# Running maxima of the gated FFN taken with accumulating tensor_scalar passes

A Trainium2 kernel in raw Bass, reviewed for correctness before it was run.

## The reference

~~~python
import numpy as np
import jax
import jax.numpy as jnp
def _softmax(x, axis=-1):
    return jax.nn.softmax(x, axis=axis)
def _gelu(x):
    return jax.nn.gelu(x, approximate=True)
def _silu(x):
    return jax.nn.silu(x)
def _sigmoid(x):
    return jax.nn.sigmoid(x)
def _layernorm(x, axis=-1, eps=1e-05):
    m = jnp.mean(x, axis=axis, keepdims=True)
    v = jnp.var(x, axis=axis, keepdims=True)
    return (x - m) / jnp.sqrt(v + eps)
def _scatter_add(tgt, idx, src, axis=0):
    return tgt.at[idx].add(src)
def _segment_sum(src, seg, n):
    return jax.ops.segment_sum(src, seg, n)
kernel_name = 'mk_xattn_ffn_d2_seqx_r4_a03c29'
def setup_inputs(seed: int=0):
    np.random.seed(seed)
    _w = jnp.asarray
    def _rec_inputs():
        import jax
        import jax.numpy as jnp
        _rk = jax.random.key(seed)
        x = -0.0005207 + 1.001 * jax.random.normal(jax.random.fold_in(_rk, 1), (32, 128, 256), jnp.float32)
        _lenS = 128 - jax.random.randint(jax.random.fold_in(_rk, 7), (32,), 0, max(1, 128 // 4) + 1, jnp.int32)
        _lenS2 = 128 - jax.random.randint(jax.random.fold_in(_rk, 8), (32,), 0, max(1, 128 // 4) + 1, jnp.int32)
        _ctx_1024P = jax.random.normal(jax.random.fold_in(_rk, 11), (32, 16, 256), jnp.float32)
        _ctx_1024c = jax.random.dirichlet(jax.random.fold_in(_rk, 511), 0.3 * jnp.ones((16,), jnp.float32), (32, 128))
        _ctx_1024t = jnp.einsum('bsk,bkd->bsd', _ctx_1024c, _ctx_1024P)
        _ctx_1024t = _ctx_1024t * jax.lax.rsqrt(jnp.mean(jnp.square(_ctx_1024t)) + 1e-12) * 0.953939
        ctx_1024 = -0.000514642 + 1.00011 * (_ctx_1024t + 0.3 * jax.random.normal(jax.random.fold_in(_rk, 611), (32, 128, 256), jnp.float32))
        _validS = jnp.arange(128)[None, :] < _lenS[:, None]
        _validS2 = jnp.arange(128)[None, :] < _lenS2[:, None]
        _causal = jnp.tril(jnp.ones((128, 128), dtype=bool))
        mask_1x1xSxS2_ik1 = jnp.where(jnp.broadcast_to(_validS2[0:1, None, None, :], (1, 1, 128, 128)), 1, 0).astype(jnp.int32)
        return (x, ctx_1024, mask_1x1xSxS2_ik1)
    x, ctx_1024, mask_1x1xSxS2_ik1 = _rec_inputs()
    def _L0_xattn_setup():
        import jax, jax.numpy as jnp
        import numpy as np
        D_MODEL = 256
        FFN = 1024
        E = 8
        K = 2
        B, S = (4, 128)
        key = jax.random.key(seed)
        ks = jax.random.split(key, 8)
        scale_in = 1.0 / np.sqrt(D_MODEL)
        scale_ffn = 1.0 / np.sqrt(FFN)
        return {'x': jax.random.normal(ks[0], (B, S, D_MODEL), jnp.float32), 'context': jax.random.normal(ks[1], (B, S, D_MODEL), jnp.float32), 'Wg': jax.random.normal(ks[2], (D_MODEL, E), jnp.float32) * scale_in, 'bg': jnp.zeros((E,), jnp.float32), 'W1': jax.random.normal(ks[3], (E, D_MODEL, FFN), jnp.float32) * scale_in, 'b1': jnp.zeros((E, FFN), jnp.float32), 'W2': jax.random.normal(ks[4], (E, FFN, D_MODEL), jnp.float32) * scale_ffn, 'b2': jnp.zeros((E, D_MODEL), jnp.float32)}
    _L0_xattn_all = _L0_xattn_setup()
    _L0_xattn_in = {k: v for k, v in _L0_xattn_all.items() if k in ('Wg', 'bg', 'W1', 'b1', 'W2', 'b2')}
    del _L0_xattn_all
    def _L0_ffn_setup():
        import jax, jax.numpy as jnp
        import numpy as np
        key = jax.random.key(seed)
        ks = jax.random.split(key, 5)
        B, Sq, M, E, H = (4, 512, 256, 8, 1024)
        x = jax.random.normal(ks[0], (B, Sq, M), dtype=jnp.float32)
        wg = jax.random.normal(ks[1], (M, E), dtype=jnp.float32) * (1.0 / np.sqrt(M))
        w1 = jax.random.normal(ks[2], (E, M, H), dtype=jnp.float32) * (1.0 / np.sqrt(M))
        b1 = jnp.zeros((E, H), dtype=jnp.float32)
        w2 = jax.random.normal(ks[3], (E, H, M), dtype=jnp.float32) * (1.0 / np.sqrt(H))
        b2 = jnp.zeros((E, M), dtype=jnp.float32)
        return {'x': x, 'wg': wg, 'w1': w1, 'b1': b1, 'w2': w2, 'b2': b2}
    _L0_ffn_all = _L0_ffn_setup()
    _L0_ffn_in = {k: v for k, v in _L0_ffn_all.items() if k in ('wg', 'w1', 'b1', 'w2', 'b2')}
    del _L0_ffn_all
    def _L1_xattn_setup():
        import jax, jax.numpy as jnp
        import numpy as np
        D_MODEL = 256
        H = 16
        D_K = D_MODEL // H
        key = jax.random.key(seed)
        ks = jax.random.split(key, 12)
        B, S = (2, 512)
        inp = {'q': jax.random.normal(ks[0], (B, S, D_MODEL), jnp.float32), 'k': jax.random.normal(ks[1], (B, S, D_MODEL), jnp.float32), 'v': jax.random.normal(ks[2], (B, S, D_MODEL), jnp.float32), 'mask': jax.random.randint(ks[3], (1, 1, S, S), 0, 2, jnp.int32)}
        s = 1.0 / np.sqrt(D_MODEL)
        inp['wq_w'] = jax.random.normal(ks[4], (D_MODEL, D_MODEL), jnp.float32) * s
        inp['wq_b'] = jnp.zeros((D_MODEL,), jnp.float32)
        inp['wk_w'] = jax.random.normal(ks[5], (D_MODEL, D_MODEL), jnp.float32) * s
        inp['wk_b'] = jnp.zeros((D_MODEL,), jnp.float32)
        inp['wv_w'] = jax.random.normal(ks[6], (D_MODEL, D_MODEL), jnp.float32) * s
        inp['wv_b'] = jnp.zeros((D_MODEL,), jnp.float32)
        inp['wo_w'] = jax.random.normal(ks[7], (D_MODEL, D_MODEL), jnp.float32) * s
        inp['wo_b'] = jnp.zeros((D_MODEL,), jnp.float32)
        return inp
    _L1_xattn_all = _L1_xattn_setup()
    _L1_xattn_in = {k: v for k, v in _L1_xattn_all.items() if k in ('wq_w', 'wq_b', 'wk_w', 'wk_b', 'wv_w', 'wv_b', 'wo_w', 'wo_b')}
    del _L1_xattn_all
    def _L1_ffn_setup():
        import jax, jax.numpy as jnp
        import numpy as np
        BLOCK = 32
        W_BITS = 4
        ACT_BITS = 16
        def act_qdq(x):
            qmax = 2.0 ** (ACT_BITS - 1) - 1.0
            scale = jnp.maximum(jnp.max(jnp.abs(x)) / qmax, 1e-12)
            return jnp.clip(jnp.round(x / scale), -qmax - 1.0, qmax) * scale
        def fixed_qdq_u16(x):
            scale = 1.0 / 65536.0
            return jnp.clip(jnp.round(x / scale), 0.0, 65535.0) * scale
        def lpbq_dequant(w):
            O, I = w.shape
            qmax = 2.0 ** (W_BITS - 1) - 1.0
            wb = w.reshape(O, I // BLOCK, BLOCK)
            s = jnp.maximum(jnp.max(jnp.abs(wb), axis=-1, keepdims=True) / qmax, 1e-12)
            wq = jnp.clip(jnp.round(wb / s), -qmax - 1.0, qmax) * s
            return wq.reshape(O, I)
        key = jax.random.key(seed)
        k1, k2, k3, k4 = jax.random.split(key, 4)
        B, S, H, I = (2, 1024, 256, 768)
        x = jax.random.normal(k1, (B, S, H), jnp.float32)
        w_gate = jax.random.normal(k2, (I, H), jnp.float32) * 0.02
        w_up = jax.random.normal(k3, (I, H), jnp.float32) * 0.02
        w_down = jax.random.normal(k4, (H, I), jnp.float32) * 0.02
        return {'x': x, 'w_gate': w_gate, 'w_up': w_up, 'w_down': w_down}
    _L1_ffn_all = _L1_ffn_setup()
    _L1_ffn_in = {k: v for k, v in _L1_ffn_all.items() if k in ('w_gate', 'w_up', 'w_down')}
    del _L1_ffn_all
    return {'x': x, 'ctx_1024': ctx_1024, 'mask_1x1xSxS2_ik1': mask_1x1xSxS2_ik1, 'L0_xattn_Wg': _L0_xattn_in['Wg'], 'L0_xattn_bg': _L0_xattn_in['bg'], 'L0_xattn_W1': _L0_xattn_in['W1'], 'L0_xattn_b1': _L0_xattn_in['b1'], 'L0_xattn_W2': _L0_xattn_in['W2'], 'L0_xattn_b2': _L0_xattn_in['b2'], 'L0_ffn_wg': _L0_ffn_in['wg'], 'L0_ffn_w1': _L0_ffn_in['w1'], 'L0_ffn_b1': _L0_ffn_in['b1'], 'L0_ffn_w2': _L0_ffn_in['w2'], 'L0_ffn_b2': _L0_ffn_in['b2'], 'L1_xattn_wq_w': _L1_xattn_in['wq_w'], 'L1_xattn_wq_b': _L1_xattn_in['wq_b'], 'L1_xattn_wk_w': _L1_xattn_in['wk_w'], 'L1_xattn_wk_b': _L1_xattn_in['wk_b'], 'L1_xattn_wv_w': _L1_xattn_in['wv_w'], 'L1_xattn_wv_b': _L1_xattn_in['wv_b'], 'L1_xattn_wo_w': _L1_xattn_in['wo_w'], 'L1_xattn_wo_b': _L1_xattn_in['wo_b'], 'L1_ffn_w_gate': _L1_ffn_in['w_gate'], 'L1_ffn_w_up': _L1_ffn_in['w_up'], 'L1_ffn_w_down': _L1_ffn_in['w_down']}
def reference(x, ctx_1024, mask_1x1xSxS2_ik1, L0_xattn_Wg, L0_xattn_bg, L0_xattn_W1, L0_xattn_b1, L0_xattn_W2, L0_xattn_b2, L0_ffn_wg, L0_ffn_w1, L0_ffn_b1, L0_ffn_w2, L0_ffn_b2, L1_xattn_wq_w, L1_xattn_wq_b, L1_xattn_wk_w, L1_xattn_wk_b, L1_xattn_wv_w, L1_xattn_wv_b, L1_xattn_wo_w, L1_xattn_wo_b, L1_ffn_w_gate, L1_ffn_w_up, L1_ffn_w_down):
    import jax
    import jax.numpy as jnp
    def _L0_xattn_ref(x, context, Wg, bg, W1, b1, W2, b2):
        import jax, jax.numpy as jnp
        import numpy as np
        D_MODEL = 256
        FFN = 1024
        E = 8
        K = 2
        B, S = (4, 128)
        logits = jnp.einsum('bsd,de->bse', context, Wg) + bg
        scores_topk, idx_topk = jax.lax.top_k(logits, K)
        weights = jax.nn.softmax(scores_topk, axis=-1)
        combine = jnp.sum(jax.nn.one_hot(idx_topk, E, dtype=weights.dtype) * weights[..., None], axis=-2)
        h = jax.nn.relu(jnp.einsum('bsd,edf->bsef', x, W1) + b1)
        y = jnp.einsum('bsef,efd->bsed', h, W2) + b2
        out = jnp.einsum('bsed,bse->bsd', y, combine)
        return out
    def _L0_ffn_ref(x, wg, w1, b1, w2, b2):
        import jax, jax.numpy as jnp
        import numpy as np
        B, Sq, M = x.shape
        E = wg.shape[1]
        S = B * Sq
        C = S // E
        xt = x.reshape(S, M)
        gates = jax.nn.softmax(xt @ wg, axis=-1)
        expert_idx = jnp.argmax(gates, axis=-1)
        mask1 = jax.nn.one_hot(expert_idx, E, dtype=xt.dtype)
        locations = jnp.cumsum(mask1, axis=0) - 1.0
        pos = jnp.sum(locations * mask1, axis=1).astype(jnp.int32)
        keep = (pos < C).astype(xt.dtype)
        gate_val = jnp.sum(gates * mask1, axis=1) * keep
        slot = expert_idx.astype(jnp.int32) * C + jnp.clip(pos, 0, C - 1)
        disp = jnp.zeros((E * C, M), dtype=xt.dtype).at[slot].add(xt * keep[:, None])
        disp = disp.reshape(E, C, M)
        h = jax.nn.relu(jnp.einsum('ecm,emh->ech', disp, w1) + b1[:, None, :])
        eo = jnp.einsum('ech,ehm->ecm', h, w2) + b2[:, None, :]
        out = eo.reshape(E * C, M)[slot] * gate_val[:, None]
        return out.reshape(B, Sq, M)
    def _L1_xattn_ref(q, k, v, mask, wq_w, wq_b, wk_w, wk_b, wv_w, wv_b, wo_w, wo_b):
        import jax, jax.numpy as jnp
        import numpy as np
        D_MODEL = 256
        H = 16
        D_K = D_MODEL // H
        B, S, _ = q.shape
        def proj(x, w, b):
            y = x @ w.T + b
            return y.reshape(B, S, H, D_K).transpose(0, 2, 1, 3)
        Q = proj(q, wq_w, wq_b)
        K = proj(k, wk_w, wk_b)
        V = proj(v, wv_w, wv_b)
        scores = jnp.einsum('bhqd,bhkd->bhqk', Q, K) / jnp.sqrt(jnp.float32(D_K))
        scores = jnp.where(mask == 0, jnp.float32(1e-09), scores)
        attn = jax.nn.softmax(scores, axis=-1)
        out = jnp.einsum('bhqk,bhkd->bhqd', attn, V)
        out = out.transpose(0, 2, 1, 3).reshape(B, S, H * D_K)
        return out @ wo_w.T + wo_b
    def _L1_ffn_ref(x, w_gate, w_up, w_down):
        import jax, jax.numpy as jnp
        import numpy as np
        BLOCK = 32
        W_BITS = 4
        ACT_BITS = 16
        def act_qdq(x):
            qmax = 2.0 ** (ACT_BITS - 1) - 1.0
            scale = jnp.maximum(jnp.max(jnp.abs(x)) / qmax, 1e-12)
            return jnp.clip(jnp.round(x / scale), -qmax - 1.0, qmax) * scale
        def fixed_qdq_u16(x):
            scale = 1.0 / 65536.0
            return jnp.clip(jnp.round(x / scale), 0.0, 65535.0) * scale
        def lpbq_dequant(w):
            O, I = w.shape
            qmax = 2.0 ** (W_BITS - 1) - 1.0
            wb = w.reshape(O, I // BLOCK, BLOCK)
            s = jnp.maximum(jnp.max(jnp.abs(wb), axis=-1, keepdims=True) / qmax, 1e-12)
            wq = jnp.clip(jnp.round(wb / s), -qmax - 1.0, qmax) * s
            return wq.reshape(O, I)
        x = act_qdq(x)
        up = act_qdq(x @ lpbq_dequant(w_up).T)
        gate = act_qdq(x @ lpbq_dequant(w_gate).T)
        sig = fixed_qdq_u16(jax.nn.sigmoid(gate))
        gate = act_qdq(gate * sig)
        o = act_qdq(gate * up)
        return o @ lpbq_dequant(w_down).T
    x = x + _L0_xattn_ref(_layernorm(x, axis=-1), ctx_1024, L0_xattn_Wg, L0_xattn_bg, L0_xattn_W1, L0_xattn_b1, L0_xattn_W2, L0_xattn_b2)
    x = x + _L0_ffn_ref(_layernorm(x, axis=-1), L0_ffn_wg, L0_ffn_w1, L0_ffn_b1, L0_ffn_w2, L0_ffn_b2)
    x = x + _L1_xattn_ref(_layernorm(x, axis=-1), ctx_1024, ctx_1024, mask_1x1xSxS2_ik1, L1_xattn_wq_w, L1_xattn_wq_b, L1_xattn_wk_w, L1_xattn_wk_b, L1_xattn_wv_w, L1_xattn_wv_b, L1_xattn_wo_w, L1_xattn_wo_b)
    x = x + _L1_ffn_ref(_layernorm(x, axis=-1), L1_ffn_w_gate, L1_ffn_w_up, L1_ffn_w_down)
    return x
_drawn_inputs = setup_inputs
def setup_inputs(seed=0):
    import zlib
    import numpy as np
    out = dict(_drawn_inputs(seed))
    spreads = {'L0_xattn_bg': (0.0, 0.1),
     'L0_xattn_b1': (0.0, 0.1),
     'L0_xattn_b2': (0.0, 0.1),
     'L0_ffn_b1': (0.0, 0.372),
     'L0_ffn_b2': (0.0, 0.267),
     'L1_xattn_wq_b': (0.0, 0.405),
     'L1_xattn_wk_b': (0.0, 0.8),
     'L1_xattn_wv_b': (0.0, 0.1),
     'L1_xattn_wo_b': (0.0, 0.1)}
    factors = {}
    for name, (base, spread) in spreads.items():
        noise = np.random.default_rng([zlib.crc32(name.encode()), seed]).standard_normal(out[name].shape)
        drawn = base * np.exp(spread * noise) if base else spread * noise
        out[name] = jnp.asarray(drawn.astype(out[name].dtype))
    for name, factor in factors.items():
        out[name] = (out[name] * factor).astype(out[name].dtype)
    return out
~~~

## The kernel before

This version passed the check below.

Parts that the change does not touch are left out, as marked.

~~~python
import concourse.bass as bass
from concourse import mybir
from contextlib import ExitStack, contextmanager
F32 = mybir.dt.float32
F16 = mybir.dt.float16
I32 = mybir.dt.int32
I16 = mybir.dt.int16
U16 = mybir.dt.uint16
ALU = mybir.AluOpType
ACT = mybir.ActivationFunctionType
AX_X = mybir.AxisListType.X
P = 128
WEIGHT_SCALE = 64.0
ROUND = 1.5 * 2.0**23
EPS = 1e-05
@contextmanager
def stage_semaphores(nc, name):
    held = []
    def sem(n):
        held.append(nc.alloc_semaphore(name=f"{name}_{n}"))
        return held[-1]
    yield sem
    nc.clear_and_free_semaphores(held)
    nc.all_engine_barrier()
class Order:
    def __init__(self, engine, semaphore):
        self.engine, self.semaphore, self.count = engine, semaphore, 0
    def __call__(self, instruction):
        instruction.then_inc(self.semaphore, 1)
        self.count = self.count + 1
        self.engine.wait_ge(self.semaphore, self.count)
    def tick(self, instruction):
        instruction.then_inc(self.semaphore, 1)
        self.count = self.count + 1
# ... lines 35 to 43 left out
def staggered(engine, count, *steps):
    ahead, behind = max(d for _, d in steps), -min(d for _, d in steps)
    def pair(m):
        for p in range(2):
            for step, distance in steps:
                j = p + distance
                if not isinstance(m, int) or 0 <= 2 * m + j < count:
                    step(m + j // 2, j % 2)
    start, end = 1 + (behind + 1) // 2, (count - ahead) // 2
    for m in range(-((ahead + 1) // 2), start):
# ... lines 54 to 58 left out
def layernorm_scales(dve, order, x_all, stats, mean_var, var, rstd, rtmp, s_var, s_root):
    V = dve
    T = x_all.shape[1]
    for t in range(T):
        order.tick(V.bn_stats(stats[:, t, :], x_all[:, t, :]))
    order.wait()
    for t in range(T):
        order.tick(V.bn_aggr(mean_var[:, t, :], stats[:, t, :]))
    order.wait()
    V.tensor_scalar(var[:], mean_var[:, :, 1], EPS, None, ALU.add).then_inc(s_var, 1)
# ... lines 69 to 76 left out
def experts(nc, name, x, gate_source, wg, bg, w1, b1, w2, b2, x_sum, normed, choices, capacity):
    tokens, D = x.shape
    E = wg.shape[1]
    F = w1.shape[2]
    T, DC, FC = tokens // P, D // P, F // P
    R = 2 * P
    if capacity is None:
        NT = (choices * tokens + E * (R - 1)) // R
        NT += -NT % 4
    else:
        NT = E * capacity // R
    NS = 2 * NT
    CHUNK = 1024
    CPE = 2 * DC * F // CHUNK
    assert DC * F == FC * D and CPE == 4 and DC == 2 and FC == 8
    GC = 4
    GROUPS = T // GC
    with ExitStack() as ctx:
        sem = ctx.enter_context(stage_semaphores(nc, name))
        def sb(n, shape, dt):
            return ctx.enter_context(nc.sbuf_tensor(f"{name}_{n}", shape, dt))
        def pb(n, shape, dt):
            return ctx.enter_context(nc.psum_tensor(f"{name}_{n}", shape, dt))
# ... lines 100 to 111 left out
        AHEAD, EARLY = 4, 6
        xT_hi = [sb(f"xT_hi{p}", [P, DC, R], F16) for p in range(2)]
        xT_lo = [sb(f"xT_lo{p}", [P, DC, R], F16) for p in range(2)]
        DW = normed.shape[1]
        xg = [sb(f"xg{b}", [P, 2, DW], F32)[:] for b in range(AHEAD)]
        GN = GC * P
# ... lines 118 to 140 left out
        HALF = tokens // 2
# ... lines 142 to 197 left out
        M = NT // 2
        Q = NT // AHEAD
        HEAD = 2
# ... lines 201 to 248 left out
        def _(pool):
# ... lines 250 to 256 left out
            nc.gpsimd.affine_select(out=before[:], in_=before[:], compare_op=ALU.is_gt, fill=0.0, base=0,
                                    pattern=[[1, P]], channel_multiplier=-1).then_inc(s_const, 1)
            kw = dict(allow_small_or_imprecise_dtypes=True)
            nc.gpsimd.iota(expert_no[:], pattern=[[1, E]], base=0, channel_multiplier=0, **kw).then_inc(s_const, 1)
            nc.gpsimd.iota(lane_no[:], pattern=[[1, P]], base=0, channel_multiplier=0, **kw).then_inc(s_const, 1)
# ... lines 262 to 312 left out
        def _(pe):
# ... lines 314 to 317 left out
            if gate_source is None:
                for c in range(DC):
                    nc.tensor.matmul(lg[:, T * E:T * E + E], ones32[:], wg_sb[:, c, :], start=(c == 0), stop=(c == DC - 1), skip_group_check=True)
            def gate_transposes(g):
                if g % 2 == 0:
# ... lines 323 to 352 left out
            pairs = oh16[:].rearrange("p t e -> p (t e)")
            nc.tensor.matmul(h_ps[:, 0, 0:T * E], before[:], pairs, start=True, stop=True)
            nc.tensor.matmul(h_ps[:, 1, 0:T * E], ones[:], pairs, start=True, stop=True).then_inc(s_count, 1)
            table = h_ps[:, 2, 0:NS]
            for c in range(choices):
                pe.wait_ge(s_pick, c + 1)
                for t in range(T):
                    mm = nc.tensor.matmul(table, pick_lane[c][:, t, :], pick_tile[c][:, t, :], start=(c == 0 and t == 0),
                                          stop=(c == choices - 1 and t == T - 1), skip_group_check=True)
            mm.then_inc(s_picked, 1)
            def transpose_in(q, i):
# ... lines 364 to 391 left out
            def layer2(m, p, e, fc):
# ... lines 393 to 397 left out
                for k in range(2):
                    out = y_ps[p][:, k * D:(k + 1) * D]
                    rows = slice(k * P, (k + 1) * P)
                    nc.tensor.matmul(out, h_hi[p][:, fc, rows], hi, start=(fc == 0 and k == 0), stop=False, skip_group_check=True)
                    nc.tensor.matmul(out, h_hi[p][:, fc, rows], lo, start=False, stop=False, skip_group_check=True)
                    last = nc.tensor.matmul(out, h_lo[p][:, fc, rows], hi, start=False, stop=(fc == FC - 1), skip_group_check=True)
                if fc == FC - 1:
                    last.then_inc(s_l2[p], 1)
            def tiles(q, experts_split, more=True):
                first_tile = isinstance(q, int) and q == 0
                e_before = None if first_tile else expert(AHEAD * q - 1)
# ... lines 409 to 425 left out
            with pe.Fori(HEAD, Q - 1) as q:
                tiles(q, True)
            e = tiles(Q - 1, True, more=False)
            for fc in range(FC):
                layer2(M - 1, 1, e, fc)
# ... lines 431 to 511 left out
        def _(dve):
            V = nc.vector
            order = Order(dve, s_dve)
            for t in range(T):
                if t % (T // 4) == 0:
                    dve.wait_ge(s_x[t // (T // 4)], 16)
                order.tick(V.bn_stats(stats[:, t, :], x_all[:, t, :]))
            order.wait()
            for t in range(T):
                order.tick(V.bn_aggr(mean_var[:, t, :], stats[:, t, :]))
            order.wait()
            V.tensor_scalar(rtmp[:], mean_var[:, :, 1], EPS, None, ALU.add).then_inc(s_var, 1)
# ... lines 524 to 531 left out
            else:
                for t in range(T):
                    if t % GC == 0:
                        dve.wait_ge(s_tr, t // GC + 1)
                    order.tick(V.tensor_scalar(x_all[:, t, :], x_all[:, t, :], mean_var[:, t, 0:1], rstd[:, t:t + 1],
                                               ALU.subtract, ALU.mult))
                order.wait()
# ... lines 539 to 555 left out
            for c in range(choices):
                order(V.tensor_reduce(best[c][:], logits, AX_X, ALU.max))
                order(V.tensor_tensor(work, logits, by_expert(best[c][:]), ALU.is_lt))
                order(V.tensor_scalar(work, work, float(E), None, ALU.mult))
                order(V.tensor_tensor(work, work, of_expert(expert_no[:]), ALU.add))
                order(V.tensor_reduce(first[:], work, AX_X, ALU.min))
                order(V.tensor_tensor(onehot[c], of_expert(expert_no[:]), by_expert(first[:]), ALU.is_equal))
                if c + 1 < choices:
# ... lines 564 to 570 left out
            else:
# ... lines 572 to 575 left out
                dve.wait_ge(s_exp, 1)
                order(V.tensor_reduce(weight[0][:], work, AX_X, ALU.add))
                order(V.reciprocal(weight[0][:], weight[0][:]))
                V.tensor_tensor(by_token[:], onehot[0], by_expert(weight[0][:]), ALU.mult).then_inc(s_wts, 1)
# ... lines 580 to 582 left out
            for e in range(E):
                order.tick(V.tensor_tensor_scan(running[:, e, :], one_t[:], total[:, e, :], 0.0, ALU.mult, ALU.add))
            order.wait()
            if capacity is None:
                order(V.tensor_scalar(tiles_of[:], running[:, :, T - 1], 1 / R, (R - 1) / R - (0.5 - 0.5 / R), ALU.mult, ALU.add))
                order(V.tensor_scalar(tiles_of[:], tiles_of[:], ROUND, -ROUND, ALU.add, ALU.add))
                order(V.tensor_scalar(tiles_of[:], tiles_of[:], 1.0, None, ALU.max))
                order(V.tensor_tensor_scan(ends_of[:], one_t[:, 0:E], tiles_of[:], 0.0, ALU.mult, ALU.add))
                order(V.tensor_tensor(start_of[:], ends_of[:], tiles_of[:], ALU.subtract))
# ... lines 592 to 601 left out
            for c in range(choices):
                order(V.tensor_tensor(logits, work, onehot[c], ALU.mult))
                order(V.tensor_reduce(first[:], logits, AX_X, ALU.add))
                order(V.tensor_scalar(slot_div[c][:], first[:], 1 / P, -0.49609375, ALU.mult, ALU.add))
                order(V.tensor_scalar(slot_div[c][:], slot_div[c][:], ROUND, -ROUND, ALU.add, ALU.add))
# ... lines 607 to 619 left out
            for c in range(choices):
                if c == 1:
                    softmax_of_two()
                order.tick(V.tensor_tensor(pick_lane[c], lanes(P), by_lane(slot_mod[c][:], P), ALU.is_equal))
                order(V.tensor_tensor(pick_tile[c], lanes(NS), by_lane(slot_div[c][:], NS), ALU.is_equal))
                V.tensor_tensor(pick_tile[c], pick_tile[c], by_lane(token_v[:], NS), ALU.mult).then_inc(s_pick, 1)
# ... lines 626 to 679 left out
            with dve.Fori(HEAD, Q - 1) as q:
                tiles(q, True)
            for i in range(AHEAD):
                m, p, j = M - 2 + i // 2, i % 2, NT - AHEAD + i
# ... lines 684 to 692 left out
BLOCK = 32
WQMAX = 7.0
def attention(nc, name, x_all, out_stats, gate_rows, w_gate, x_sum, context, mask, wq, bq, wk, bk, wv, bv, wo, bo):
    B = x_all.shape[1]
    D = x_all.shape[2]
    DC = D // P
    H = 16
    DK = D // H
    HC = H // 2
    V1 = DK + 1
    QS = WEIGHT_SCALE * float(DK) ** 0.5
    assert D == 2 * P and DK == 16
    with ExitStack() as ctx:
        sem = ctx.enter_context(stage_semaphores(nc, name))
        def sb(n, shape, dt):
            return ctx.enter_context(nc.sbuf_tensor(f"{name}_{n}", shape, dt))
        def pb(n, shape, dt):
            return ctx.enter_context(nc.psum_tensor(f"{name}_{n}", shape, dt))
# ... lines 711 to 746 left out
        NB = gate_rows.shape[1] // BLOCK
# ... lines 748 to 750 left out
        S = pb("S", [P, 2, HC, P], F32)
# ... lines 752 to 773 left out
        M = B // 2
        QB = B // 4
        def slots(engine, slot, between=None):
            def run(group, i):
                def on(step, distance, *args):
                    j = i + distance
                    if isinstance(group, int) and not 0 <= 4 * group + j < B:
                        return
                    step(2 * group + j // 2, j % 2, j % 4, *args)
                slot(on)
            first, last_ = 1, B // 4 - 1
# ... lines 785 to 850 left out
        def _(pe):
# ... lines 852 to 900 left out
            def scores(m, p, i, r):
# ... lines 902 to 906 left out
                for c in range(HC):
                    mm = nc.tensor.matmul(S[:, r, c, :], qT[p][rows, c, :], kT[p][rows, c, :], start=True, stop=True)
                mm.then_inc(s_s[r][p], 1)
            def prob_transposes(m, p, i, r):
# ... lines 911 to 914 left out
            def value_products(m, p, i, r):
# ... lines 916 to 918 left out
                for c in range(HC):
                    h = r * HC + c
                    mm = nc.tensor.matmul(out_ps[:, h * V1:(h + 1) * V1], probT[:, h, :], v32[i][:, 2 * c + r, :],
                                          start=True, stop=True)
                if r == 1:
                    mm.then_inc(s_pv[p], 1)
# ... lines 925 to 952 left out
        def _(act):
            A = nc.scalar
# ... lines 955 to 1004 left out
        def _(dve):
            V = nc.vector
# ... lines 1007 to 1015 left out
            for src, dst in ((wT_hi, kvT_hi), (wT_lo, kvT_lo)):
                for i in range(2):
                    order.tick(V.tensor_copy(dst[:, :, i * D:(i + 1) * D], src[:, 1 + i]))
            order.tick(V.tensor_scalar(biases[:, 0, :], biases[:, 0, :], 1 / float(DK) ** 0.5, None, ALU.mult))
            order(V.tensor_scalar(masked[:], mask_sb[:], 0, None, ALU.is_equal))
            V.nop().then_inc(s_prep, 1)
            def statistics(q):
                dve.wait_ge(s_x[q], 16)
                for t in range(q * QB, (q + 1) * QB):
                    order.tick(V.bn_stats(stats[:, t, :], x_all[:, t, :]))
            def variances(tiles):
                order.wait()
                for t in range(tiles.start, tiles.stop):
                    order.tick(V.bn_aggr(mean_var[:, t, :], stats[:, t, :]))
                order.wait()
                V.tensor_scalar(var[:, tiles], mean_var[:, tiles, 1], EPS, None, ALU.add).then_inc(s_var, 1)
# ... lines 1032 to 1043 left out
            def between(n):
# ... lines 1045 to 1050 left out
                if n == 4 * (B // 4 - 1):
                    dve.wait_ge(s_gate, 16)
                    order(V.tensor_reduce(g_scale[:], gate_blocks, AX_X, ALU.max, apply_absolute_value=True))
                    order(V.tensor_scalar(g_scale[:], g_scale[:], 1 / WQMAX, 1e-12, ALU.mult, ALU.max))
                    V.reciprocal(g_inv[:], g_scale[:]).then_inc(s_gscale, 1)
            def normalise(m, p, i):
# ... lines 1057 to 1081 left out
            def softmax_top(m, p, i, r):
# ... lines 1083 to 1086 left out
                this(dve, s_mask[r], m, p)
                V.tensor_reduce(top[:, r * HC:(r + 1) * HC], S[:, r], AX_X, ALU.max).then_inc(s_top[r][p], 1)
            def softmax_shift(m, p, i, r):
                this(dve, s_top[r], m, p)
# ... lines 1091 to 1126 left out
            for p in range(2):
                dve.wait_ge(s_done[p], M)
def low16(ap):
    return ap.bitcast(I16).rearrange("p (n two) -> p n two", two=2)[:, :, 0]
def gated_ffn(nc, name, x_all, stats, act_all, I, w_up, w_down, up_raw, out):
    T, D = x_all.shape[1], x_all.shape[2]
    tokens = T * P
    DC, IC = D // P, I // P
    QMAX = 2.0**15 - 1
    N = 512
    TG = tokens // N
    GW = IC * N
    ON_ACT = 22
    MAX_AT = (7, 15, ON_ACT - 1)
    COLS = TG * GW
    CB = 1024
    STEPS = COLS // CB
    CW = 2048
    WIDE = COLS // CW
    NP = TG * IC
    BANKS = 4
    UB = 4
    PAIRS = T // 2
    SIG_ROUND = 192.0
    SIG_TOP = 65535.0 / 65536.0
    with ExitStack() as ctx:
        sem = ctx.enter_context(stage_semaphores(nc, name))
        def sb(n, shape, dt):
            return ctx.enter_context(nc.sbuf_tensor(f"{name}_{n}", shape, dt))
        def pb(n, shape, dt):
            return ctx.enter_context(nc.psum_tensor(f"{name}_{n}", shape, dt))
        flat = act_all[:]
        W = IC * D
        y_at = COLS - T * D
        y_all = flat[:, y_at:COLS].rearrange("p (t d) -> p t d", d=D)
        yT = sb("yT", [P, 2, DC, tokens], F16)
        yT_hi, yT_lo = yT[:, 0], yT[:, 1]
        guT_hi = sb("guT_hi", [P, 2, DC, I], F16)
        guT_lo = sb("guT_lo", [P, 2, DC, I], F16)
        dT_hi = sb("dT_hi", [P, IC, D], F16)
        dT_lo = sb("dT_lo", [P, IC, D], F16)
        ident = sb("ident", [P, P], F32)
        round_c = sb("round_c", [P, 1], F32)
        shift = sb("shift", [P, T], F32)
        mean_var = sb("mean_var", [P, T, 2], F32)
        rstd = sb("rstd", [P, T], F32)
        var = sb("var", [P, T], F32)
        rtmp = sb("rtmp", [P, T], F32)
        NB = W // BLOCK
        b_scale = sb("b_scale", [P, NB], F32)
        b_inv = sb("b_inv", [P, NB], F32)
        maxes = sb("maxes", [P, 2, NP], F32)
        step_max = sb("step_max", [P, T], F32)
        largest = sb("largest", [P, 5], F32)
        reduced = sb("reduced", [P, 5], F32)
        scale = sb("scale", [P, 5], F32)
        to_int = sb("to_int", [P, 5], F32)
        tmp = sb("tmp", [P, 5], F32)
        unit = sb("unit", [P, 3], F32)
        u_all = sb("u_all", [P, UB, N], F32)
        u_out = [u_all[:, p, :] for p in range(UB)]
        work = sb("work", [P, 4, CB], F32)
        w_in = [flat[:, 0:W], u_all[:].rearrange("p b n -> p (b n)")[:, 0:W], work[:, 2:4].rearrange("p a c -> p (a c)")[:, 0:W]]
        rounded = [work[:, p, :] for p in range(2)]
        SB = 4
        sig = [work[:, p, :] for p in range(SB)]
        wide = [work[:, 2 * p:2 * p + 2, :].rearrange("p a c -> p (a c)") for p in range(2)]
        later = yT[:].rearrange("p h c t -> p (h c t)").bitcast(F32).rearrange("p (n c) -> p n c", c=CW)
        LB = 4
        parts = [[yT[:, h, p, 0:GW // 2].rearrange("p (c t) -> p c t", c=IC) for p in range(2)] for h in range(2)]
        ps = [pb(f"ps{i}", [P, N], F32) for i in range(8)]
        s_w = [sem(f"rows{i}_loaded") for i in range(3)]
        s_const = sem("constants"); s_pool = sem("pool_order"); s_dve = sem("dve_order")
        s_var = sem("variance"); s_root = sem("root"); s_shift = sem("norm_scales"); s_norm = sem("tiles_normalised")
        s_deq = sem("weights_dequantised"); s_wt = sem("weights_transposed"); s_wh = sem("weights_hi"); s_wl = sem("weights_lo")
        s_big = sem("largest_ready"); s_red = sem("largest_reduced"); s_scale = sem("scales_ready")
        s_t = sem("x_rounded"); s_qt = sem("x_transposed"); s_qh = sem("yT_hi_ready"); s_ql = sem("yT_lo_ready")
        s_pr = sem("product_in_bank"); s_ev = sem("bank_copied"); s_um = sem("up_max_taken")
        s_us = [sem(f"up{i}_stored") for i in range(UB)]
        s_g = {k: sem("gate_" + k) for k in ("rounded", "sigmoid", "sig", "product", "max")}
        s_later = [sem(f"later{i}_loaded") for i in range(LB)]
        s_o = {k: sem("o_" + k) for k in ("up_rounded", "rounded", "product")}
        s_d = {k: sem("down_" + k) for k in ("rounded", "hi", "lo", "product", "out")}
        s_out = [sem(f"out{p}_stored") for p in range(2)]
        s_go = sem("act_goes_on")
        BIG_X, BIG_GATE, BIG_UP, BIG_GATED, BIG_O = range(5)
        def weight_group(i, j):
            if i < 2:
                return [w_in[i][:, c * D + d * P:c * D + d * P + P] for c in (2 * j, 2 * j + 1) for d in range(DC)]
            return [w_in[i][:, r * I + c * P:r * I + c * P + P] for c in (2 * j, 2 * j + 1) for r in range(DC)]
        def weight_parts(i, j, w, d):
            if i < 2:
                return w[:, i, :, 2 * j * P:2 * (j + 1) * P].rearrange("p r (c q) -> p c r q", q=P)
            return d[:, 2 * j:2 * j + 2, :].rearrange("p c (r q) -> p c r q", q=P)
        WG = IC // 2
        def gate_at(g, c):
            return flat[:, g * GW + c * N:g * GW + (c + 1) * N]
        def step(i):
            return flat[:, i * CB:(i + 1) * CB]
        def wide_step(i):
            return flat[:, i * CW:(i + 1) * CW]
        def pair_of_tiles(q):
            g, h = divmod(q, 2)
            return flat[:, g * GW:(g + 1) * GW].rearrange("p (c t) -> p c t", c=IC)[:, :, h * 2 * P:(h + 1) * 2 * P]
        block = ctx.enter_context(nc.Block())
        @block.sync
        def _(sp):
            sp.dma_start(w_in[1].rearrange("p (c d) -> p c d", d=D), w_up.rearrange("(c p) d -> p c d", p=P)).then_inc(s_w[1], 16)
            sp.dma_start(w_in[2].rearrange("p (c i) -> p c i", i=I), w_down.rearrange("(c p) i -> p c i", p=P)).then_inc(s_w[2], 16)
            for n in range(NP):
                sp.wait_ge(s_ev, NP + n + 1)
                sp.dma_start(up_raw[:, n * N:(n + 1) * N], u_out[n % UB]).then_inc(s_us[n % UB], 16)
            for b in range(UB):
                sp.wait_ge(s_us[b], 16 * (NP // UB))
            sp.wait_ge(s_pr, 2 * NP)
            for i in range(WIDE):
                free(sp, s_o["product"], i - LB + 1)
                sp.dma_start(later[:, i % LB, :], up_raw[:, i * CW:(i + 1) * CW]).then_inc(s_later[i % LB], 16)
            out_pairs = out.rearrange("(q k p) d -> q p k d", k=2, p=P)
            for q in range(PAIRS):
                sp.wait_ge(s_d["out"], q + 1)
                sp.dma_start(out_pairs[q], u_out[q % 2].rearrange("p (k d) -> p k d", k=2)).then_inc(s_out[q % 2], 16)
            for p in range(2):
                sp.wait_ge(s_out[p], 16 * PAIRS // 2)
        @block.gpsimd
        def _(pool):
# ... lines 1253 to 1257 left out
            for n, col in enumerate((BIG_X, BIG_GATE, BIG_UP, BIG_GATED, BIG_O)):
                pool.wait_ge(s_big, n + 1)
                nc.gpsimd.partition_all_reduce(reduced[:, col:col + 1], largest[:, col:col + 1], P,
                                               bass.bass_isa.ReduceOp.max).then_inc(s_red, 1)
        @block.tensor
        def _(pe):
# ... lines 1264 to 1311 left out
            for q in range(PAIRS):
# ... lines 1313 to 1316 left out
                for t in range(2):
                    bank = ps[q % 2][:, t * D:(t + 1) * D]
                    rows_t = slice(t * P, (t + 1) * P)
                    for c in range(IC):
                        nc.tensor.matmul(bank, hi[:, c, rows_t], dT_hi[:, c, :], start=(c == 0 and t == 0), stop=False, skip_group_check=True)
                        nc.tensor.matmul(bank, hi[:, c, rows_t], dT_lo[:, c, :], start=False, stop=False, skip_group_check=True)
                        mm = nc.tensor.matmul(bank, lo[:, c, rows_t], dT_hi[:, c, :], start=False, stop=(c == IC - 1), skip_group_check=True)
                mm.then_inc(s_d["product"], 1)
        @block.scalar
        def _(act):
            A = nc.scalar
# ... lines 1328 to 1348 left out
            def evict_up(n):
                act.wait_ge(s_pr, NP + n + 1)
                if n >= UB:
                    act.wait_ge(s_us[n % UB], 16 * (n // UB))
                    act.wait_ge(s_um, n - UB + 1)
                A.activation(u_out[n % UB], ps[4 + (NP + n) % BANKS][:], ACT.Copy).then_inc(s_ev, 1)
            for j in range(WG):
                weights_hi(0, j)
# ... lines 1357 to 1381 left out
            def round_gate(i):
                A.activation(step(i), step(i), ACT.Identity, bias=round_c[:], scale=to_int[:, 1:2]).then_inc(s_g["rounded"], 1)
            def sigmoid(i):
                act.wait_ge(s_g["rounded"], i + 1)
                if i >= SB:
                    act.wait_ge(s_g["product"], i - SB + 1)
                A.activation(sig[i % SB], low16(step(i)), ACT.Sigmoid, scale=scale[:, 1:2]).then_inc(s_g["sigmoid"], 1)
            act.wait_ge(s_scale, 2)
            round_gate(0)
# ... lines 1391 to 1400 left out
            def round_gated(i):
                A.activation(wide_step(i), wide_step(i), ACT.Identity, bias=round_c[:], scale=to_int[:, 3:4]).then_inc(s_o["rounded"], 1)
            act.wait_ge(s_scale, 3)
            round_up(0)
# ... lines 1405 to 1426 left out
        def _(dve):
            V = nc.vector
            order = Order(dve, s_dve)
            for t in range(T):
                order.tick(V.bn_aggr(mean_var[:, t, :], stats[:, t, :]))
            order.wait()
            V.tensor_scalar(var[:], mean_var[:, :, 1], EPS, None, ALU.add).then_inc(s_var, 1)
# ... lines 1434 to 1440 left out
            def dequantise(i, k):
                blocks = w_in[i].rearrange("p (b k) -> p b k", k=BLOCK)
                if k == 0:
                    dve.wait_ge(s_w[i], 16)
                    order(V.tensor_reduce(b_scale[:], blocks, AX_X, ALU.max, apply_absolute_value=True))
                    order(V.tensor_scalar(b_scale[:], b_scale[:], 1 / WQMAX, 1e-12, ALU.mult, ALU.max))
                    order(V.reciprocal(b_inv[:], b_scale[:]))
                if k == 1:
# ... lines 1449 to 1462 left out
            def new_scale(c, unit):
                big = reduced[:, c:c + 1]
                if unit is not None:
                    order(V.tensor_scalar(tmp[:, c:c + 1], big, unit, None, ALU.mult))
                    big = tmp[:, c:c + 1]
                order(V.tensor_scalar(scale[:, c:c + 1], big, 1 / QMAX, 1e-12, ALU.mult, ALU.max))
                order(V.reciprocal(to_int[:, c:c + 1], scale[:, c:c + 1]))
                if unit is not None:
                    order(V.tensor_scalar(to_int[:, c:c + 1], to_int[:, c:c + 1], unit, None, ALU.mult))
            def tokens_lo(q):
                dve.wait_ge(s_qh, q + 1)
                V.tensor_tensor(yT_lo[:, :, q * 2 * P:(q + 1) * 2 * P], low16(ps[2 + q % 2][:]).rearrange("p (c t) -> p c t", c=DC),
                                yT_hi[:, :, q * 2 * P:(q + 1) * 2 * P], ALU.subtract).then_inc(s_ql, 1)
            def largest_of(first, end):
                order.tick(V.tensor_reduce(step_max[:, first:end], y_all[:, first:end, :], AX_X, ALU.max, apply_absolute_value=True))
            for j in range(WG):
                weights_lo(0, j)
            for t in range(ON_ACT, T):
                order.tick(V.tensor_scalar(y_all[:, t, :], x_all[:, t, :], mean_var[:, t, 0:1], rstd[:, t:t + 1],
                                           ALU.subtract, ALU.mult))
            order.wait()
            largest_of(ON_ACT, T)
            for n, end in enumerate(MAX_AT):
                dve.wait_ge(s_norm, n + 1)
                largest_of(MAX_AT[n - 1] + 1 if n else 0, end + 1)
            order.wait()
            V.tensor_reduce(largest[:, BIG_X:BIG_X + 1], step_max[:, 0:T], AX_X, ALU.max).then_inc(s_big, 1)
            dve.wait_ge(s_red, 1)
            new_scale(0, None)
            V.nop().then_inc(s_scale, 1)
            for q in range(2):
                tokens_lo(q)
            order(V.tensor_scalar(unit[:, 0:1], scale[:, 0:1], 1 / WEIGHT_SCALE, None, ALU.mult))
            for g in range(TG):
                for c0 in range(IC):
                    n = g * IC + c0
                    dve.wait_ge(s_ev, n + 1)
                    order.tick(V.tensor_reduce(maxes[:, 0, n:n + 1], gate_at(g, c0), AX_X, ALU.max, apply_absolute_value=True))
                    if g + 1 < TG and c0 in (1, 3):
                        tokens_lo(2 * g + 2 + c0 // 2)
                if g < 4:
                    for k in (2 * g, 2 * g + 1):
                        dequantise(1 + k // 4, k % 4)
                if g >= 2:
                    weights_lo(1 + (g - 2) // WG, (g - 2) % WG)
            order.wait()
            V.tensor_reduce(largest[:, BIG_GATE:BIG_GATE + 1], maxes[:, 0, :], AX_X, ALU.max).then_inc(s_big, 1)
            dve.wait_ge(s_red, 2)
            new_scale(1, unit[:, 0:1])
            V.nop().then_inc(s_scale, 1)
            order(V.tensor_scalar(unit[:, 1:2], scale[:, 1:2], 2.0**-16, None, ALU.mult))
            def sigmoid_integers(i):
                dve.wait_ge(s_g["sigmoid"], i + 1)
                V.tensor_scalar(sig[i % SB], sig[i % SB], SIG_TOP, SIG_ROUND, ALU.min, ALU.add).then_inc(s_g["sig"], 1)
            def gated(i):
                dve.wait_ge(s_g["sig"], i + 1)
                V.tensor_tensor(step(i), low16(step(i)), sig[i % SB].bitcast(U16).rearrange("p (n two) -> p n two", two=2)[:, :, 0],
                                ALU.mult).then_inc(s_g["product"], 1)
            def gated_max(i):
                dve.wait_ge(s_g["product"], i + 1)
                V.tensor_reduce(step_max[:, i:i + 1], step(i), AX_X, ALU.max, apply_absolute_value=True).then_inc(s_g["max"], 1)
            for i in range(STEPS):
                sigmoid_integers(i)
                if i > 0:
                    gated_max(i - 1)
                gated(i)
                for n in (2 * i, 2 * i + 1):
                    dve.wait_ge(s_ev, NP + n + 1)
                    V.tensor_reduce(maxes[:, 1, n:n + 1], u_out[n % UB], AX_X, ALU.max, apply_absolute_value=True).then_inc(s_um, 1)
            dve.wait_ge(s_um, NP)
            V.tensor_reduce(largest[:, BIG_UP:BIG_UP + 1], maxes[:, 1, :], AX_X, ALU.max).then_inc(s_big, 1)
            gated_max(STEPS - 1)
            dve.wait_ge(s_red, 3)
            new_scale(2, unit[:, 0:1])
            V.nop().then_inc(s_scale, 1)
            dve.wait_ge(s_g["max"], STEPS)
            V.tensor_reduce(largest[:, BIG_GATED:BIG_GATED + 1], step_max[:, 0:STEPS], AX_X, ALU.max).then_inc(s_big, 1)
            dve.wait_ge(s_red, 4)
            new_scale(3, unit[:, 1:2])
            V.nop().then_inc(s_scale, 1)
            order(V.tensor_tensor(unit[:, 2:3], scale[:, 2:3], scale[:, 3:4], ALU.mult))
            def o_max(i):
                dve.wait_ge(s_o["product"], i + 1)
                order.tick(V.tensor_reduce(step_max[:, i:i + 1], wide_step(i), AX_X, ALU.max, apply_absolute_value=True))
            for i in range(WIDE):
                dve.wait_ge(s_o["rounded"], i + 1)
                dve.wait_ge(s_o["up_rounded"], i + 1)
                V.tensor_tensor(wide_step(i), low16(wide_step(i)), low16(later[:, i % LB, :]), ALU.mult).then_inc(s_o["product"], 1)
                if i > 0:
                    o_max(i - 1)
            o_max(WIDE - 1)
            order.wait()
            V.tensor_reduce(largest[:, BIG_O:BIG_O + 1], step_max[:, 0:WIDE], AX_X, ALU.max).then_inc(s_big, 1)
            dve.wait_ge(s_red, 5)
            new_scale(4, unit[:, 2:3])
            V.nop().then_inc(s_scale, 1)
            order(V.tensor_scalar(tmp[:, 4:5], scale[:, 4:5], 1 / WEIGHT_SCALE, None, ALU.mult))
            def product_lo(q):
                dve.wait_ge(s_d["hi"], q + 1)
                V.tensor_tensor(parts[1][q % 2].rearrange("p c t -> p (c t)"), low16(wide[q % 2][:, 0:GW // 2]),
                                parts[0][q % 2].rearrange("p c t -> p (c t)"), ALU.subtract).then_inc(s_d["lo"], 1)
            def add_to_x(q):
                dve.wait_ge(s_d["product"], q + 1)
                if q >= 2:
                    dve.wait_ge(s_out[q % 2], 16 * (q // 2))
                V.scalar_tensor_tensor(u_out[q % 2], ps[q % 2][:], tmp[:, 4:5],
                                       x_all[:, 2 * q:2 * q + 2, :].rearrange("p a d -> p (a d)"), ALU.mult, ALU.add).then_inc(s_d["out"], 1)
            product_lo(0)
            for q in range(PAIRS):
                if q + 1 < PAIRS:
                    product_lo(q + 1)
                add_to_x(q)
def two_layers(nc, x, context, mask, e2, e1, attn, ffn, out):
    tokens, D = x.shape
    E = e1["wg"].shape[1]
    I = ffn["w_gate"].shape[0]
    x_sum = nc.dram_tensor("x_sum", (tokens + P, D), F32, kind="Internal").ap()
    normed = nc.dram_tensor("normed", (tokens + P, D + E), F32, kind="Internal").ap()
    up_raw = nc.dram_tensor("up_raw", (P, I // P * tokens), F32, kind="Internal").ap()
    experts(nc, "top2", x, context, e2["wg"], e2["bg"], e2["w1"], e2["b1"], e2["w2"], e2["b2"], x_sum, normed, 2, None)
    experts(nc, "top1", x_sum[0:tokens], None, e1["wg"], None, e1["w1"], e1["b1"], e1["w2"], e1["b2"], x_sum, normed, 1,
            tokens // E)
    with nc.sbuf_tensor("x_held", [P, tokens // P, D], F32) as x_held, \
            nc.sbuf_tensor("stats_held", [P, tokens // P, 6], F32) as stats_held, \
            nc.sbuf_tensor("ffn_act_all", [P, I // P * tokens], F32) as act_all:
        attention(nc, "attn", x_held, stats_held, act_all[:, 0:I // P * D], ffn["w_gate"], x_sum[0:tokens], context, mask, **attn)
        gated_ffn(nc, "ffn", x_held, stats_held, act_all, I, ffn["w_up"], ffn["w_down"], up_raw, out)
NAMES = ["x", "ctx_1024", "mask_1x1xSxS2_ik1",
         "L0_xattn_Wg", "L0_xattn_bg", "L0_xattn_W1", "L0_xattn_b1", "L0_xattn_W2", "L0_xattn_b2",
         "L0_ffn_wg", "L0_ffn_w1", "L0_ffn_b1", "L0_ffn_w2", "L0_ffn_b2",
         "L1_xattn_wq_w", "L1_xattn_wq_b", "L1_xattn_wk_w", "L1_xattn_wk_b",
         "L1_xattn_wv_w", "L1_xattn_wv_b", "L1_xattn_wo_w", "L1_xattn_wo_b",
         "L1_ffn_w_gate", "L1_ffn_w_up", "L1_ffn_w_down"]
def kernel(**inputs):
    import numpy as np
    import concourse.bacc as bacc
    from concourse.bass_utils import run_bass_kernel_spmd
    nc = bacc.Bacc("TRN2", target_bir_lowering=False, num_devices=1)
    arrays, a = {}, {}
    for name in NAMES:
        array = np.ascontiguousarray(inputs[name])
        arrays[f"in_{name}"] = array
        a[name] = nc.dram_tensor(f"in_{name}", array.shape, mybir.dt.from_np(array.dtype), kind="ExternalInput").ap()
    shape = inputs["x"].shape
    out = nc.dram_tensor("out", shape, F32, kind="ExternalOutput").ap()
# ... lines 1608 to 1618 left out
~~~

## The change

The last FFN takes the range of three large streams for its 16-bit activation quantisation: the raw up product, gate times sigmoid, and their product. This version takes each partial maximum with an elementwise `tensor_scalar` whose accumulator output holds the maximum, in place of `tensor_reduce`. The gated and product streams are multiplied by 1.0 in place. The up stream goes to a new scratch tile `passed`, because the up tile is being stored by DMA at the same time.

~~~diff
--- before.py
+++ after.py
@@ -1183,8 +1183,9 @@
         to_int = sb("to_int", [P, 5], F32)
         tmp = sb("tmp", [P, 5], F32)
         unit = sb("unit", [P, 3], F32)
         u_all = sb("u_all", [P, UB, N], F32)
+        passed = sb("passed", [P, N], F32)
         u_out = [u_all[:, p, :] for p in range(UB)]
         work = sb("work", [P, 4, CB], F32)
         w_in = [flat[:, 0:W], u_all[:].rearrange("p b n -> p (b n)")[:, 0:W], work[:, 2:4].rearrange("p a c -> p (a c)")[:, 0:W]]
         rounded = [work[:, p, :] for p in range(2)]
@@ -1519,17 +1520,19 @@
                 V.tensor_tensor(step(i), low16(step(i)), sig[i % SB].bitcast(U16).rearrange("p (n two) -> p n two", two=2)[:, :, 0],
                                 ALU.mult).then_inc(s_g["product"], 1)
             def gated_max(i):
                 dve.wait_ge(s_g["product"], i + 1)
-                V.tensor_reduce(step_max[:, i:i + 1], step(i), AX_X, ALU.max, apply_absolute_value=True).then_inc(s_g["max"], 1)
+                V.tensor_scalar(step(i), step(i), 1.0, 0.0, ALU.mult, ALU.max,
+                                accum_out=step_max[:, i:i + 1]).then_inc(s_g["max"], 1)
             for i in range(STEPS):
                 sigmoid_integers(i)
                 if i > 0:
                     gated_max(i - 1)
                 gated(i)
                 for n in (2 * i, 2 * i + 1):
                     dve.wait_ge(s_ev, NP + n + 1)
-                    V.tensor_reduce(maxes[:, 1, n:n + 1], u_out[n % UB], AX_X, ALU.max, apply_absolute_value=True).then_inc(s_um, 1)
+                    V.tensor_scalar(passed[:], u_out[n % UB], 1.0, 0.0, ALU.mult, ALU.max,
+                                    accum_out=maxes[:, 1, n:n + 1]).then_inc(s_um, 1)
             dve.wait_ge(s_um, NP)
             V.tensor_reduce(largest[:, BIG_UP:BIG_UP + 1], maxes[:, 1, :], AX_X, ALU.max).then_inc(s_big, 1)
             gated_max(STEPS - 1)
             dve.wait_ge(s_red, 3)
@@ -1542,9 +1545,10 @@
             V.nop().then_inc(s_scale, 1)
             order(V.tensor_tensor(unit[:, 2:3], scale[:, 2:3], scale[:, 3:4], ALU.mult))
             def o_max(i):
                 dve.wait_ge(s_o["product"], i + 1)
-                order.tick(V.tensor_reduce(step_max[:, i:i + 1], wide_step(i), AX_X, ALU.max, apply_absolute_value=True))
+                order.tick(V.tensor_scalar(wide_step(i), wide_step(i), 1.0, 0.0, ALU.mult, ALU.max,
+                                           accum_out=step_max[:, i:i + 1]))
             for i in range(WIDE):
                 dve.wait_ge(s_o["rounded"], i + 1)
                 dve.wait_ge(s_o["up_rounded"], i + 1)
                 V.tensor_tensor(wide_step(i), low16(wide_step(i)), low16(later[:, i % LB, :]), ALU.mult).then_inc(s_o["product"], 1)
~~~

## The check

The check is the build for the chip, then a run in the instruction-level simulator with its race detector on. The run must end, and the outputs must be finite and agree with the reference within bounds. The ways it can end:

A. it passes
B. a data race: two accesses to the same memory (SBUF, PSUM or DRAM) that nothing orders, a PSUM bank conflict among them
C. a semaphore race: a wait that different increments can meet, or an increment or clear that is not ordered with a wait and can change what the wait sees
D. deadlock or hang: instructions wait on each other for ever, whether the build finds the cycle, the simulator stops, or the run times out
E. NaN or inf turns up in an output or on the way
F. wrong values: finite, but they differ from the reference by more than the check allows
G. a read of memory that was never written or still holds another tile's data, or an access out of bounds
H. the build refuses the kernel: no space, an operand or instruction that the hardware rules do not allow, or a check of the builder such as low-precision accumulation
I. the chip stops the program with an error

## The review, before the run

**What the maxima must be.** The reference uses `jnp.max(jnp.abs(x)) / qmax` for each scale. The old passes had `apply_absolute_value=True`. The new ones have `1.0, 0.0, ALU.mult, ALU.max`, in which nothing takes an absolute value. The X and gate maxima keep the old form.

- **Gated.** x·sigmoid(x) never goes below about -0.28, while its largest value is positive and larger. A signed maximum gives the same range.
- **Up.** About 4096·768 = 3.1M roughly symmetric values. The extreme is negative about half the time.
- **O.** Gated times up has either sign, with heavier tails. Again the extreme is negative about half the time.

If the negative extreme is larger, `scale` is too small and the scaled integer falls below -32768. There is no clip. Rounding is an `Identity` activation with `bias=round_c[:]`, and the integer is then read by `low16`, an int16 view. Such an integer wraps to a large positive one. A wrapped o value of about -0.8 is off by about 1.6. Through `w_down` entries of about 0.02 that gives errors near 0.03 over that token's 256 outputs. A wrapped up value does the same in proportion to its gate.

**What is written back.** `gated_max` writes `step(i)` and `o_max` writes `wide_step(i)` in place. If op1 only reduces, with 0.0 as seed, the data pass unchanged. If op1 is also applied elementwise, every negative gated value and every negative o becomes 0, and the output is plainly wrong. No line shown settles which; both readings lose the absolute value.

**`passed`.** One [P, 512] tile is written by all 48 up passes. The pass for n waits on `s_ev`. `evict_up(n)` waits for `s_um` >= n-3, so pass n is ordered after pass n-4 but not after n-1. Two consecutive DVE writes to `passed` have only program order. Nothing reads the tile, so values are safe. A detector that wants a semaphore for same-engine write-after-write would report a race.

**In-place writes against other engines.** These look safe.
- `gated_max(i)` waits `s_g["product"]` >= i+1. ACT's sigmoid read of that step came before `gated(i)`. The fourth scale is published only after `dve.wait_ge(s_g["max"], STEPS)`, through `s_big` and `s_red`, and the gated rounding needs that scale.
- `o_max(i)` waits `s_o["product"]` >= i+1. It is ticked and covered by `order.wait()` before the fifth maximum, so the down stage should follow it.
- In the up passes `u_out` is still only read by DVE; `s_um` and `s_us` guard its reuse there.

**Counts.** COLS = 24576, STEPS = 24, WIDE = 12, NP = 48. `s_um` reaches 48, `s_g["max"]` 24, `s_big` 5 as before. No wait changed, so no new deadlock is visible.

**Space.** x_held 32768, stats 768, act_all 98304, yT 32768, guT 12288, dT 6144, work 16384, u_all 8192 and the small tiles come to about 209.9 KB. `passed` adds 2048, giving about 211,956 bytes. The Trainium skill's SBUF page gives 224 - 16, about 208 KiB usable. It fits with about 1 KB left, before padding.

**Reads, shapes and rules.** Inputs and outputs match in shape, and within each of the three streams every accumulator target is a distinct fp32 [P, 1] column written before it is read. The builder may still restrict accumulator operations. Finite data and a seed of 0.0 give no NaN; the 1e-12 floor keeps the reciprocals finite.

**Speed.** The same SBUF page excludes the accumulator form of `tensor_scalar` from the two-port modes, so the gain is doubtful too.

**Least trust.** The signed maximum with in-place write in `o_max`, then `passed`. A pass needs the positive extreme to win in both up and o, or the bounds to tolerate a few wrapped values, and op1 must not alter the written data.

A 17%, B 26%, C 1%, D 1%, E 1%, F 41%, G 1%, H 11%, I 1%

Forecast: F.

## The result

The version failed with a data race.

~~~text
RaceCondition: Single-core race (core 0)
WRITE(ffn_passed) without proper synchronization with prior op WRITE(ffn_passed) which is DVE instruction #1849, but this WRITE is only synchronized with DVE instructions through #1847.
Prior Instruction I-21717 : DVE TensorScalarPtr wait:S[ffn_bank_copied]>=49 out=[dt.float32@ffn_passed_set:[[512, 128], [1, 512]], dt.float32@ffn_maxes_set+48:[[96, 128], [1, 1]]] in=[dt.float32@ffn_u_all_set:[[2048, 128], [1, 512]], 1, 0] op0=AluOpType.mult reverse0=False op1=AluOpType.max reverse1=False apply_transpose=False is_tensor_scalar_addr=False is_scalar_tensor_tensor=False is_tensor_tensor_scan=False negate_second_output=False  update:S[ffn_up_max_taken]++1
Current Instruction I-21719 : DVE TensorScalarPtr wait:S[ffn_bank_copied]>=50 out=[dt.float32@ffn_passed_set:[[512, 128], [1, 512]], dt.float32@ffn_maxes_set+49:[[96, 128], [1, 1]]] in=[dt.float32@ffn_u_all_set+512:[[2048, 128], [1, 512]], 1, 0] op0=AluOpType.mult reverse0=False op1=AluOpType.max reverse1=False apply_transpose=False is_tensor_scalar_addr=False is_scalar_tensor_tensor=False is_tensor_tensor_scan=False negate_second_output=False  update:S[ffn_up_max_taken]++1
~~~

## Why

**The fault.** The change adds one scratch tile, `passed = sb("passed", [P, N], F32)`. Every up-maximum pass writes all of it:

`V.tensor_scalar(passed[:], u_out[n % UB], 1.0, 0.0, ALU.mult, ALU.max, accum_out=maxes[:, 1, n:n + 1])`

The old `tensor_reduce` wrote only `maxes[:, 1, n:n + 1]`, a different column for each n, so two neighbouring passes needed no order between them. The new passes share an output, but the only wait in front of each is still `dve.wait_ge(s_ev, NP + n + 1)`.

**Placing the message.** NP is 48. The prior instruction waits for `ffn_bank_copied` >= 49 and the current one for >= 50, so they are the passes for n = 0 and n = 1, both in trip i = 0. Their accumulator targets, `ffn_maxes_set+48` and `+49`, agree.

In that trip DVE issues `sigmoid_integers(0)`, `gated(0)`, pass 0 and pass 1. `gated(0)` waits `dve.wait_ge(s_g["sig"], i + 1)`, which proves `sigmoid_integers(0)` finished. No wait after it covers a later DVE instruction. If waits are not numbered, `sigmoid_integers(0)` is #1847, `gated(0)` #1848 and pass 0 #1849. This matches "only synchronized with DVE instructions through #1847".

The path through ScalarE does not help. Pass 1 waits for an eviction by ACT. `evict_up(n)` waits on `s_um` only for n >= UB, and then only for passes up to n-4.

**How far it reaches.** The word "through" suggests that a wait covers all earlier DVE instructions. Then pass 2i is ordered after pass 2i-1: `sigmoid_integers(i)` comes after pass 2i-1 in code, and `gated(i)` waits for it before pass 2i. What remains is pass 2i against pass 2i+1, in each of the 24 trips. The run shows only the first pair.

**Smallest repair (not run).** Put `dve.wait_ge(s_um, n)` before each pass. `s_um` rises once per pass and only DVE raises it, so the wait holds pass n until passes 0 to n-1 are complete. It cannot deadlock, because those passes come earlier in the same queue. This orders the two writes. It costs a wait for every pass. A second `passed` slot chosen by n % 2 would also separate the pair, but by the review's count of about 211,956 bytes another 2,048 would exceed the limit of about 208 KiB.

Going back to the old `tensor_reduce` for the up maximum would remove the tile and the race together (not run).

**What has nothing to do with it.** The in-place writes of `gated_max` and `o_max` are not in the message. Each waits for its own step's product before writing. They come after the reported pass in DVE's queue, so the run does not clear them.

**Not settled.** The run stopped on the race, so it says nothing about values. The new passes drop `apply_absolute_value=True`, and whether `ALU.max` with 0.0 also clips the written data is not shown. With the wait added, the kernel may still give wrong outputs. Nor does the run show whether the accumulating form is faster.

## On a chip

This fault alone should do no harm: no line reads `passed`, so the order in which the two writes land changes no result, and the maxima go to separate columns. That rests on the code; the run shows only that the checker objects.

## The review in hindsight

The review found the place, the tile and the missing order: "Two consecutive DVE writes to `passed` have only program order." It then chose F.

The step that went wrong is "A detector that wants a semaphore for same-engine write-after-write would report a race", left as an open condition. The code answered it in part: DVE waits on increments that DVE itself made, as in `dve.wait_ge(s_g["product"], i + 1)` in `gated_max` and throughout `Order`. A kernel that pays for such waits treats program order as insufficient, at least for reading what the same engine has just written.

It also did not weigh which fault comes first. A race is raised when the second pass of trip 0 runs, while wrong values show only when the outputs are compared. With both suspected, B should have stood above F.

One detail was too broad. "pass n is ordered after pass n-4 but not after n-1" overlooks that `gated(i)` waits for `sigmoid_integers(i)`, which by the checker's wording orders passes of different trips. Only the two passes inside one trip lack an order.

## What to carry to other kernels

When a reduction that wrote only its result becomes an elementwise pass with an accumulator, it gains a full-size output; list that output, whether in a new tile or in place, with its writers, readers and ordering. A scratch tile that nobody reads still needs an order between its writers for this race detector when both are on DVE, as here: find the semaphore wait that covers the previous writer, or add a wait or an explicit drain. If a race and a value fault are both suspected, ask which the check meets first.
